# A change to a kernel

A Trainium2 kernel in raw Bass. Each change is traced through the code before it is run; then its result is given, and at the end why.

## The inputs

From the reference program:

~~~python
kernel_name = 'mk_adj_ffn_d1_adj_r2_58db5b'
~~~

The reference program's inputs, by name, type and shape:

~~~text
x: float32 [16, 512, 256]
adj: float32 [16, 512, 512]
L0_gnn_W1: float32 [512, 256]
L0_gnn_b1: float32 [512]
L0_gnn_gamma: float32 [512]
L0_gnn_beta: float32 [512]
L0_gnn_W2: float32 [256, 512]
L0_gnn_b2: float32 [256]
L0_ffn_router_w: float32 [256, 4]
L0_ffn_router_b: float32 [4]
L0_ffn_expert_w: float32 [4, 256, 256]
L0_ffn_expert_b: float32 [4, 256]
L0_ffn_out_w: float32 [256, 256]
L0_ffn_out_b: float32 [256]
L0_ffn_norm_w: float32 [256]
~~~

## The kernel

This version passes the check below. Parts that the changes do not touch are left out, as marked.

~~~python
from contextlib import ExitStack
import concourse.bass as bass
from concourse import mybir
ALU = mybir.AluOpType
ACT = mybir.ActivationFunctionType
F32 = mybir.dt.float32
F16 = mybir.dt.float16
BF16 = mybir.dt.bfloat16
I32 = mybir.dt.int32
X = mybir.AxisListType.X
P = 128
EPS_LN = 1e-5
EPS_RMS = 1e-6
XS = 2.0 ** 11
# ... lines 15 to 18 left out
def build(nc, x, adj, adjt, wrow, w1t, b1, gamma, beta, w2t, b2, rw, rb, ew, eb, ow, ob, nw, out):
    N, C, D = x.shape[0], adj.shape[1], x.shape[3]
    DH = w1t.shape[1]
    NE = ew.shape[1]
    CT, KD, KH = C // P, D // P, DH // P
    CG = 2
    assert (C, D, DH, NE) == (512, 256, 512, 4)
    with ExitStack() as ctx:
        def sb(name, shape, dt):
            return ctx.enter_context(nc.sbuf_tensor(name, shape, dt))
        def sem(name):
            return ctx.enter_context(nc.semaphore(name))
        bank = [ctx.enter_context(nc.psum_tensor(f"bank{i}", [P, 512], F32)) for i in range(8)]
        A1_BANK, D_BANK, A2_BANK, DEG_BANK = (0, 3), 2, (4, 1), 7
        DEG = slice(64, 64 + CT)
        A3_BANK, HNT_BANK, V_BANK, U_BANK, B3_BANK = (0, 3, 4, 1), (2, 0, 2, 0), (1, 2), (3, 4), (1, 2)
        XT_BANK, R_BANK, E_BANK, O_BANK = (5, 6), 7, (5, 6, 7, 5, 6, 7, 5, 6), (6, 7)
        MT_BANK, MB_BANK = 2, (3, 4, 3, 4)
# ... lines 37 to 44 left out
        ewh, ewl = sb("ewh", [P, KD, NE * D], F16), sb("ewl", [P, KD, NE * D], F16)
        owh, owl = sb("owh", [P, KD, D], F16), sb("owl", [P, KD, D], F16)
        rwh, rwl = sb("rwh", [P, KD, NE], F16), sb("rwl", [P, KD, NE], F16)
        gam, bet = sb("gam", [P, KH], F32), sb("bet", [P, KH], F32)
        b1b = sb("b1b", [P, DH], F32)
        nwb = sb("nwb", [P, D], F32)
        rbb = sb("rbb", [P, CT, NE], F32)
        ebcol = sb("ebcol", [P, NE * D // P], F32)
# ... lines 53 to 67 left out
        ksc = sb("ksc", [P, 8], F32)
        ident = sb("ident", [P, P], F32)
        ident16 = sb("ident16", [P, P], F16)
        one16 = sb("one16", [P, 1], F16)
        epsln, epsrms = sb("epsln", [P, CT], F32), sb("epsrms", [P, CT], F32)
        mhalf, mone = sb("mhalf", [P, CT], F32), sb("mone", [P, CT], F32)
        tri = sb("tri", [P, CT, NE, NE], F32)
        sel = sb("sel", [P, NE, P], F16)
# ... lines 76 to 78 left out
        xin = sb("xin", [P, CT, D], F32)
# ... lines 80 to 87 left out
        xn = sb("xn", [P, CT, D], F32)
        xsh, xsl = sb("xsh", [P, CT, D], F16), sb("xsl", [P, CT, D], F16)
        xb = sb("xb", [P, CT, D], F32)
# ... lines 91 to 103 left out
        x1 = sb("x1", [P, CT, D], F32)
# ... lines 105 to 107 left out
        x2 = sb("x2", [P, CT, D], F32)
        x2o = sb("x2o", [P, CT, D], F32)
        xth, xtl = sb("xth", [P, KD, C], F16), sb("xtl", [P, KD, C], F16)
        spare, spare_p = sb("spare", [P, 1], F32), sb("spare_p", [P, 1], F32)
        lg = sb("lg", [P, CT, NE], F32)
        ldf, tie, beat = (sb(n, [P, CT, NE, NE], F32) for n in ("ldf", "tie", "beat"))
        rank, lsel, arg, th, wt, mask = (sb(n, [P, CT, NE], F32) for n in ("rank", "lsel", "arg", "th", "wt", "mask"))
        lsum = sb("lsum", [P, CT], F32)
        silu = sb("silu", [P, 4, 512], F32)
        m16 = sb("m16", [P, CT, P], F16)
        mt16 = sb("mt16", [P, C], F16)
        comb = sb("comb", [P, KD, C], F32)
        cth, ctl = sb("cth", [P, KD, C], F16), sb("ctl", [P, KD, C], F16)
        y = sb("y", [P, CT, D], F32)
        ysq = sb("ysq", [P, D], F32)
        yms, yme, yrr = (sb(n, [P, CT], F32) for n in ("yms", "yme", "yrr"))
        yf = sb("yf", [P, CT, D], F32)
# ... lines 125 to 128 left out
        table_set, a_abs, b_abs, c_abs, a_hi, b_hi, c_hi = (
            sem(n) for n in ("table_set", "a_abs", "b_abs", "c_abs", "a_hi", "b_hi", "c_hi"))
        own, a_mag, b_mag, c_mag = (sem(n) for n in ("own", "a_mag", "b_mag", "c_mag"))
        a_scale, b_scale, c_scale = (sem(n) for n in ("a_scale", "b_scale", "c_scale"))
        a_lo, b_lo, c_lo, vb_dn = (sem(n) for n in ("a_lo", "b_lo", "c_lo", "vb_dn"))
        bw_rdy = sem("bw_rdy")
        x_in, adj_in, adjt_in, x1_st, out_st = sem("x_in"), sem("adj_in"), sem("adjt_in"), sem("x1_st"), sem("out_st")
        deg_rdy, a3_rdy, hnt_rdy = sem("deg_rdy"), sem("a3_rdy"), sem("hnt_rdy")
        a1_rdy, a2_rdy, v_rdy, u_rdy, b3_rdy = (sem(n) for n in ("a1_rdy", "a2_rdy", "v_rdy", "u_rdy", "b3_rdy"))
        xt_rdy, o_rdy = sem("xt_rdy"), sem("o_rdy")
        d_rdy, lg_rdy, mt_rdy = sem("d_rdy"), sem("lg_rdy"), sem("mt_rdy")
        mb_rdy = sem("mb_rdy")
        e_rdy = sem("e_rdy")
        a1_hi, relu_dn, hn_dn, hnt_hi, u_hi, x2_dn, sq_dn, xn_dn = (
            sem(n) for n in ("a1_hi", "relu_dn", "hn_dn", "hnt_hi", "u_hi", "x2_dn", "sq_dn", "xn_dn"))
        a2_hi, v_hi, xt_hi, ct_hi = (sem(n) for n in ("a2_hi", "v_hi", "xt_hi", "ct_hi"))
        xs_hi, th_dn, mt_cp = sem("xs_hi"), sem("th_dn"), sem("mt_cp")
        silu_dn = sem("silu_dn")
        h_made, ht_made, xs_lo, xstat, lg_dn, arg_dn, mask_dn = (
            sem(n) for n in ("h_made", "ht_made", "xs_lo", "xstat", "lg_dn", "arg_dn", "mask_dn"))
        d_step = sem("d_step")
        r_step = sem("r_step")
        a1_lo, z_dn, hbn_dn, hstat, hnt_lo, u_lo, x1_dn, ybn_dn, xbn_dn, yf_dn = (
            sem(n) for n in ("a1_lo", "z_dn", "hbn_dn", "hstat", "hnt_lo", "u_lo", "x1_dn", "ybn_dn", "xbn_dn", "yf_dn"))
# ... lines 153 to 172 stand in the diff
            sp.dma_start(wf[:, :, :], wrow).then_inc(wrow_in, 16)
            sp.dma_start(xin[:, :, :], x[0]).then_inc(x_in, 16)
            for dst, src in ((bet[:, :], beta), (gam[:, :], gamma),
                             (w2f[:, :, :], w2t.rearrange("(k p) f -> p k f", p=P))):
                sp.dma_start(dst, src).then_inc(b_in, 16)
            sp.dma_start(adjin[:, :, :], adj[0].rearrange("(t p) e -> p t e", p=P)).then_inc(adj_in, 16)
            for dst, src in ((w1f[:, :, :], w1t.rearrange("(k p) h -> p k h", p=P)),
                             (b1b[:, :], b1.to_broadcast([P, DH]))):
                sp.dma_start(dst, src).then_inc(a_in, 16)
            sp.dma_start(adjtin[:, :, :], adjt[0].rearrange("(t p) c -> p t c", p=P)).then_inc(adjt_in, 16)
            for dst, src in (
                (ewf[:, :, :].rearrange("p k (e h) -> p k e h", e=NE), ew.rearrange("(k p) e h -> p k e h", p=P)),
                (owf[:, :, :], ow.rearrange("(k p) h -> p k h", p=P)),
                (rwf[:, :, :], rw.rearrange("(k p) e -> p k e", p=P)),
                (ebcol[:, :], eb),
                (nwb[:, :], nw.to_broadcast([P, D])), (rbb[:, 0, :], rb.to_broadcast([P, NE])),
            ):
                sp.dma_start(dst, src).then_inc(c_in, 16)
            def body(sp, g, conv, ffn, late, prep):
                if prep:
                    sp.wait_ge(xn_dn, 4 * g + 4)
                    sp.dma_start(xin[:, :, :], x[g + 1]).then_inc(x_in, 16)
                    sp.wait_ge(h_made, g + 1)
                    sp.dma_start(adjin[:, :, :], adj[g + 1].rearrange("(t p) e -> p t e", p=P)).then_inc(adj_in, 16)
                    sp.wait_ge(ht_made, g + 1)
                    sp.dma_start(adjtin[:, :, :], adjt[g + 1].rearrange("(t p) c -> p t c", p=P)).then_inc(adjt_in, 16)
                if ffn:
                    f = g - 1
                    sp.wait_ge(x1_dn, 4 * f + 4)
                    sp.dma_start(out[f], x1[:, :, :]).then_inc(x1_st, 16)
                if conv:
                    sp.wait_ge(xn_dn, 4 * g + 4)
                    sp.dma_start(xb[:, :, :], xn[:, :, :]).then_inc(xn_kept, 16)
                if conv and not ffn:
                    sp.wait_ge(vb_dn, 1)
                    for part in range(3):
                        sp.dma_start(vbias[32 * part:32 * part + 1, :], vbparts[:, part, :]).then_inc(vb_row, 16)
                if ffn:
# ... lines 211 to 218 stand in the diff
            nc.gpsimd.memset(epsln[:, :], EPS_LN).then_inc(tables, 1)
            nc.gpsimd.memset(mhalf[:, :], -0.5).then_inc(tables, 1)
            nc.gpsimd.memset(mone[:, :], -1.0).then_inc(tables, 1)
            nc.gpsimd.memset(ident16[:, :], 0.0).then_inc(tables, 1)
            nc.gpsimd.memset(ident[:, :], 0.0).then_inc(tables, 1)
            nc.gpsimd.memset(tri[:, :, :, :], 1.0).then_inc(tables, 1)
            nc.gpsimd.memset(epsrms[:, :], EPS_RMS).then_inc(tables, 1)
            nc.gpsimd.memset(mags[:, :], 0.0).then_inc(tables, 1)
            nc.gpsimd.memset(ones4[:, :], 1.0).then_inc(tables, 1)
            nc.gpsimd.memset(ones[:, :], 1.0).then_inc(tables, 1)
            nc.gpsimd.memset(sel[:, :, :], 0.0).then_inc(tables, 1)
            nc.gpsimd.memset(vbias[:, :], 0.0).then_inc(tables, 1)
            nc.gpsimd.memset(m16[:, :, :], 0.0).then_inc(tables, 1)
            nc.gpsimd.memset(one16[:, :], 1.0).then_inc(tables, 1)
            gp.wait_ge(tables, 14)
            for m in (ident16, ident):
                gp.affine_select(out=m[:, :], in_=m[:, :], compare_op=ALU.not_equal, fill=1.0, base=0,
                                 pattern=[[-1, P]], channel_multiplier=1).then_inc(tables, 1)
            gp.affine_select(out=tri[:, :, :, :], in_=tri[:, :, :, :], compare_op=ALU.is_gt, fill=0.0, base=0,
                             pattern=[[0, CT], [1, NE], [-1, NE]], channel_multiplier=0).then_inc(tables, 1)
            for i, part in enumerate((0, NE)):
                gp.wait_ge(tables, 17 + i)
                gp.affine_select(out=sel[:, :, :], in_=sel[:, :, :], compare_op=ALU.not_equal, fill=1.0, base=-part,
# ... lines 242 to 250 left out
            ALL = slice(0, CT)
            def split_w():
# ... lines 253 to 258 left out
                gp.wait_ge(wp_dn, 3)
                tt(wr2[:, :, :], wr1[:, :, :], wparts[:, :, :, 1], ALU.subtract).then_inc(wp_dn, 1)
                gp.wait_ge(wp_dn, 4)
                nc.gpsimd.tensor_copy(wparts[:, :, :, 2], wr2[:, :, :]).then_inc(wp_dn, 1)
                gp.wait_ge(wp_dn, 5)
            def prep_x(g, again=True):
                if again:
                    gp.wait_ge(d_rdy, g)
                root(xstat, xmv, xve, xrs, xnm, xnb, xrs_st, g, 4, 0, ALL, 1, 1)
                if not again:
                    split_w()
                nc.gpsimd.tensor_copy(wcur[:, :, :], wparts[:, g, :, :]).then_inc(w_cur, 1)
            def add_x(g):
                gp.wait_ge(xn_kept, 16 * g + 16)
                gp.dma_start(xb[:, :, :], x[g], accum_op=ALU.add).then_inc(xb_x, 16)
            def add_b2(g):
                gp.wait_ge(xb_x, 16 * g + 16)
                tt(spare_p[:, :], mone[:, 0:1], mone[:, 0:1], ALU.mult)
                gp.dma_start(xb[:, :, :], b2, accum_op=ALU.add).then_inc(xb_dn, 16)
            def add_x2(f):
                gp.wait_ge(x2_dn, 4 * f + 4)
# ... lines 280 to 296 stand in the diff
                    add_x2(f)
                if conv and ffn:
                    add_x(g)
                if conv:
                    for t in range(CT):
                        root(hstat, hmv, hve, hrs, hnm, hnb, hrs_st, g, 16, 4 * t, slice(t, t + 1), 4, t + 1)
                    if not ffn:
# ... lines 304 to 320 stand in the diff
            def prep_x(g, tiles, again=True):
                if tiles[0] == 0:
                    act.wait_ge(xrs_st, 4 * g + 4)
                    if again:
                        act.wait_ge(xn_kept, 16 * g)
                        act.wait_ge(xs_lo, g)
                for t in tiles:
                    af(xn[:, t, :], xin[:, t, :], ACT.Identity, bias=xnb[:, t:t + 1],
                       scale=xrs[:, t:t + 1]).then_inc(xn_dn, 1)
            def prep_x_hi(g, again=True):
                act.wait_ge(xn_dn, 4 * g + 4)
                if again:
                    act.wait_ge(a1_rdy, 2 * g)
                af(xsh[:, :, :], xn[:, :, :], ACT.Copy, scale=XS).then_inc(xs_hi, 1)
            act.wait_ge(tables, 1)
            af(ysq[:, 0:1], epsln[:, 0:1], ACT.Silu).then_inc(table_set, 1)
            def flat3(t):
                return t[:, :, :].rearrange("p k n -> p (k n)")
            def setup_abs_a():
                act.wait_ge(a_in, 32)
                af(absbuf[:, 0, :], flat3(w1f), ACT.Abs).then_inc(a_abs, 1)
# ... lines 342 to 363 left out
            def expert(act, f, i):
# ... lines 365 to 367 left out
                af(silu[:, i % 4, :], bank[E_BANK[i]][:, :], ACT.Silu, bias=ebcol[:, i:i + 1],
                   scale=ksc[:, 2:3]).then_inc(silu_dn, 1)
# ... lines 370 to 375 left out
            def norm_h(act, g, t):
                act.wait_ge(hrs_st, 16 * g + 4 * t + 4)
                af(hn[:, t, :], r[:, t, :], ACT.Identity, bias=hnb[:, t:t + 1],
                   scale=hrs[:, t:t + 1]).then_inc(hn_dn, 1)
# ... lines 380 to 390 left out
            def squares(act, f, j):
                act.wait_ge(y_dn, 2 * f + j + 1)
                for t in range(CG * j, CG * j + CG):
                    if t > 0:
                        act.wait_ge(sq_dn, 4 * f + t)
                    af(ysq[:, :], y[:, t, :], ACT.Square, scale=D ** -0.5, accum_out=yms[:, t:t + 1]).then_inc(sq_dn, 1)
# ... lines 397 to 402 left out
            def x2_part(act, f, j):
                act.wait_ge(yrs_st, 8 * f + 4 * j + 4)
                for t in range(CG * j, CG * j + CG):
                    af(x2[:, t, :], x1[:, t, :], ACT.Identity, bias=ynb[:, t:t + 1],
                       scale=yrs[:, t:t + 1]).then_inc(x2_dn, 1)
            def body(act, g, conv, ffn, late, prep):
# ... lines 409 to 494 left out
                if conv:
                    v_part(act, g, 1)
                if conv:
                    for e in range(CT):
                        if e % CG == 0:
                            act.wait_ge(u_rdy, 2 * g + e // CG + 1)
                        af(uh[:, e, :], bank[U_BANK[e // CG]][:, D * (e % CG):D * (e % CG) + D], ACT.Copy,
                           scale=be[:, e:e + 1]).then_inc(u_hi, 1)
                if conv and not ffn:
# ... lines 504 to 513 stand in the diff
            TT, TS, STT = v.tensor_tensor, v.tensor_scalar, v.scalar_tensor_tensor
            count = [0]
            def done(ins):
                count[0] += 1
# ... lines 518 to 524 stand in the diff
                    dve.wait_ge(u_rdy, 2 * g)
                TS(h16[:, :, :], adjin[:, :, :], 0.0, None, ALU.not_equal).then_inc(h_made, 1)
            def prep_ht(g):
                dve.wait_ge(adjt_in, 16 * g + 16)
                TS(ht16[:, :, :], adjtin[:, :, :], 0.0, None, ALU.not_equal).then_inc(ht_made, 1)
            def prep_x_stats(g):
                dve.wait_ge(x_in, 16 * g + 16)
                for t in range(CT):
                    v.bn_stats(xbn[:, t, :], xin[:, t, :]).then_inc(xbn_dn, 1)
            def prep_x_aggr(g, again=True):
# ... lines 535 to 538 left out
                for t in range(CT):
                    ins = v.bn_aggr(xmv[:, t, :], xbn[:, t, :])
                ins.then_inc(xstat, 1)
            def prep_x_lo(g):
                dve.wait_ge(xs_hi, g + 1)
                STT(xsl[:, :, :], xn[:, :, :], XS, xsh[:, :, :], ALU.mult, ALU.subtract).then_inc(xs_lo, 1)
# ... lines 545 to 586 left out
            def setup_bias(src, n, col, scale, parts, s_dn):
                done(TS(bval[:, 0:n], src[:, :], wsc[:, col:col + 1], scale, ALU.mult, ALU.mult))
                for part in range(3):
                    ins = v.tensor_copy(parts[:, part, :], bval[:, 0:n])
# ... lines 591 to 655 left out
            def y_part(f, j):
                dve.wait_ge(o_rdy, 2 * f + j + 1)
                if j == 0:
                    dve.wait_ge(x2o_dn, 16 * f + 16)
                s = slice(CG * j, CG * j + CG)
                STT(y[:, s, :], bank[O_BANK[j]][:, :].rearrange("p (t d) -> p t d", t=CG), ksc[:, 3:4], x2o[:, s, :],
                    ALU.mult, ALU.add).then_inc(y_dn, 1)
            def a1_part(g, j):
                dve.wait_ge(a1_hi, 4 * g + CG * j + CG)
                for e in range(CG * j, CG * j + CG):
                    STT(a1l[:, e, :], bank[A1_BANK[j]][:, D * (e % CG):D * (e % CG) + D], be[:, e:e + 1], a1h[:, e, :],
                        ALU.mult, ALU.subtract).then_inc(a1_lo, 1)
            def d_vector(g):
                dve.wait_ge(d_rdy, g + 1)
                v.reduce_sum(dsum[:, :], bank[D_BANK][:, 0:CT * 4].rearrange("p (t w) -> p t w", w=4)[:, :, 0:3],
                             X).then_inc(d_step, 1)
                dve.wait_ge(d_step, 6 * g + 1)
                TS(dclip[:, :], dsum[:, :], 1.2e-38, None, ALU.max).then_inc(d_step, 1)
                dve.wait_ge(d_step, 6 * g + 2)
                v.reciprocal(drec[:, :], dclip[:, :]).then_inc(d_step, 1)
                dve.wait_ge(d_step, 6 * g + 3)
                STT(dn[:, :], dsum[:, :], 0.0, drec[:, :], ALU.is_gt, ALU.mult).then_inc(d_step, 1)
                dve.wait_ge(d_step, 6 * g + 4)
                TS(dna[:, :], dn[:, :], ksc[:, 0:1], None, ALU.mult).then_inc(d_step, 1)
            def route(f):
                dve.wait_ge(lg_rdy, f + 1)
                STT(lg[:, :, :], bank[R_BANK][:, 0:CT * NE].rearrange("p (t e) -> p t e", e=NE), ksc[:, 4:5],
                    rbb[:, :, :], ALU.mult, ALU.add).then_inc(lg_dn, 1)
                dve.wait_ge(lg_dn, f + 1)
# ... lines 685 to 693 stand in the diff
                STT(lsel[:, :, :], rank[:, :, :], 1.5, lg[:, :, :], ALU.is_lt, ALU.mult).then_inc(r_step, 1)
                dve.wait_ge(r_step, 9 * f + 5)
                v.reduce_sum(lsum[:, :], lsel[:, :, :], X).then_inc(r_step, 1)
                dve.wait_ge(r_step, 9 * f + 6)
                STT(arg[:, :, :], lsum[:, :].unsqueeze(2).to_broadcast([P, CT, NE]), -0.5, lg[:, :, :],
                    ALU.mult, ALU.add).then_inc(arg_dn, 1)
            def make_mask(f):
                dve.wait_ge(th_dn, f + 1)
                TS(wt[:, :, :], th[:, :, :], 0.5, 0.5, ALU.mult, ALU.add).then_inc(r_step, 1)
                dve.wait_ge(r_step, 9 * f + 7)
                STT(mask[:, :, :], rank[:, :, :], 1.5, wt[:, :, :], ALU.is_lt, ALU.mult).then_inc(r_step, 1)
                dve.wait_ge(r_step, 9 * f + 8)
                v.tensor_copy(m16[:, :, 0:NE], mask[:, :, :]).then_inc(r_step, 1)
                dve.wait_ge(r_step, 9 * f + 9)
                TT(m16[:, :, NE:2 * NE], mask[:, :, :], m16[:, :, 0:NE], ALU.subtract).then_inc(mask_dn, 1)
            def finish(q, tiles, last, again):
                if again and tiles[0] == 0:
                    dve.wait_ge(out_st, 32 * q)
                for t in tiles:
                    dve.wait_ge(rr_st, 2 * q + (4 if last and t >= CG else 2))
                    STT(yf[:, t, :], y[:, t, :], yrr[:, t:t + 1], nwb[:, :], ALU.mult, ALU.mult).then_inc(yf_dn, 1)
            def x1_half(g, j, again):
                if j == 0:
                    dve.wait_ge(xb_dn, 16 * g + 16)
                    dve.wait_ge(d_step, 6 * g + 6)
                    if again:
                        dve.wait_ge(x1_st, 16 * g)
                dve.wait_ge(b3_rdy, 2 * g + j + 1)
                for t in range(CG * j, CG * j + CG):
                    STT(x1[:, t, :], bank[B3_BANK[j]][:, D * (t % CG):D * (t % CG) + D],
                        dnb[:, t:t + 1], xb[:, t, :], ALU.mult, ALU.add).then_inc(x1_dn, 1)
            def stats_x1(g, j):
                for t in range(CG * j, CG * j + CG):
                    dve.wait_ge(x1_dn, 4 * g + t + 1)
                    v.bn_stats(ybn[:, t, :], x1[:, t, :]).then_inc(ybn_dn, 1)
                dve.wait_ge(ybn_dn, 4 * g + CG * j + CG)
                v.memset(spare[:, :], 0.0)
                for t in range(CG * j, CG * j + CG):
                    ins = v.bn_aggr(ymv[:, t, :], ybn[:, t, :])
                ins.then_inc(ystat, 1)
# ... lines 734 to 738 left out
            def body(dve, g, conv, ffn, late, prep):
# ... lines 740 to 851 left out
                if conv:
                    hnt_part(g, 3)
                    if not ffn:
                        largest(c_turn, slice(EX, RW + 1), 2, c_top)
                    v_part(g, 0)
                    if not ffn:
                        prep_x_stats(g + 1)
                        prep_x_aggr(g + 1)
                if ffn:
                    ct_part(f, 0)
                    ct_part(f, 1)
                if conv:
                    v_part(g, 1)
                    if not ffn:
# ... lines 866 to 872 stand in the diff
                        if e % CG == 0:
# ... lines 874 to 886 stand in the diff
            def three(outp, lh, ll, rh, rl, first, last):
                mm(outp, lh, rh, start=first, stop=False)
                mm(outp, lh, rl, start=False, stop=False)
                return mm(outp, ll, rh, start=False, stop=last)
            def beta_w2():
                pe.wait_ge(b_in, 48)
                for m in range(D // P):
                    for k in range(KH):
                        ins = mm(bank[6][:, m:m + 1], w2f[:, k, :].rearrange("p (n m) -> p m n", m=D // P)[:, m, :], bet[:, k:k + 1],
                                 start=(k == 0), stop=(k == KH - 1))
                ins.then_inc(bw_rdy, 1)
            def turn_mags(s_mag, cols, i, s_turn):
                pe.wait_ge(s_mag, 1)
                nc.tensor.transpose(bank[5][0:cols.stop - cols.start, P * i:P * i + P], mags[:, cols],
                                    ident[:, :]).then_inc(s_turn, 1)
            def spread_max(s_top, n, i, s_max):
                pe.wait_ge(s_top, 1)
                mm(bank[5][:, 384 + 8 * i:384 + 8 * i + n], ones4[0:n, :], topd[0:n, i, 0:n],
                   start=True, stop=True).then_inc(s_max, 1)
            def expert_half(f, i):
                if i == 2:
                    pe.wait_ge(lg_dn, f + 1)
                if i >= 3:
                    pe.wait_ge(silu_dn, 8 * f + i - 2)
                for k in range(KD):
                    ins = three(bank[E_BANK[i]][:, :], ewh[:, k, P * i:P * i + P], ewl[:, k, P * i:P * i + P],
                                xth[:, k, :], xtl[:, k, :], k == 0, k == KD - 1)
                ins.then_inc(e_rdy, 1)
            def transposed_mask(f):
                pe.wait_ge(mask_dn, f + 1)
                for t in range(CT):
                    ins = nc.tensor.transpose(bank[MT_BANK][:, 0:256].bitcast(F16)[:, P * t:P * t + P],
# ... lines 919 to 928 left out
            def transposed_h(g, t):
# ... lines 930 to 932 left out
                for k in range(KH):
                    ins = nc.tensor.transpose(bank[HNT_BANK[t]][:, P * k:P * k + P], hn[:, t, P * k:P * k + P], ident[:, :])
                ins.then_inc(hnt_rdy, 1)
            def v_tile(g, t):
# ... lines 937 to 941 left out
                for k in range(KH):
                    ins = three(b, hnth[:, t, P * k:P * k + P], hntl[:, t, P * k:P * k + P], w2h[:, k, :], w2l[:, k, :],
# ... lines 944 to 946 left out
            def out_product(f, j):
                pe.wait_ge(ct_lo, 2 * f + j + 1)
                for t in range(CG * j, CG * j + CG):
                    b = bank[O_BANK[j]][:, D * (t % CG):D * (t % CG) + D]
                    for k in range(KD):
                        ins = three(b, cth[:, k, P * t:P * t + P], ctl[:, k, P * t:P * t + P], owh[:, k, :], owl[:, k, :],
                                    k == 0, k == KD - 1)
                ins.then_inc(o_rdy, 1)
            def incidence(g, banks, weights, hi, lo, s_lo, per, s_rdy):
                def part(e, ks):
                    b = bank[banks[e // CG]][:, D * (e % CG):D * (e % CG) + D]
                    for k in ks:
                        mm(b, weights[:, k, P * e:P * e + P], hi[:, k, :], start=(k == 0), stop=False)
                        ins = mm(b, weights[:, k, P * e:P * e + P], lo[:, k, :], start=False, stop=(k == CT - 1))
                    return ins
# ... lines 962 to 982 left out
            def body(pe, g, conv, ffn, late, prep):
                f = g - 1
                if conv:
# ... lines 986 to 1013 left out
                    for t in range(CT):
                        for k in range(CT):
                            ins = mm(bank[D_BANK][:, 4 * t:4 * t + 3], ht16[:, k, P * t:P * t + P], wcur[:, k, :],
# ... lines 1017 to 1023 left out
                if ffn:
                    for j in range(2):
                        pe.wait_ge(x2_dn, 4 * f + CG * j + CG)
                        for k in range(KD):
                            for t in range(CG):
                                ins = nc.tensor.transpose(bank[XT_BANK[j]][:, 256 * k + P * t:256 * k + P * t + P],
# ... lines 1030 to 1035 left out
                if ffn:
# ... lines 1037 to 1039 left out
                    for t in range(CT):
                        for k in range(KD):
                            ins = three(bank[R_BANK][:, NE * t:NE * t + NE], xth[:, k, P * t:P * t + P],
# ... lines 1043 to 1048 left out
                if conv:
                    if not ffn:
                        pe.wait_ge(a_lo, 1)
                    for t in range(CT):
                        for k in range(KD):
                            if t == 0:
                                pe.wait_ge(a2_lo, 2 * g + k + 1)
                            ins = three(bank[A3_BANK[t]][:, :], a2h[:, k, P * t:P * t + P], a2l[:, k, P * t:P * t + P],
# ... lines 1057 to 1079 left out
                    pe.wait_ge(vb_row, 48)
                if conv:
                    v_tile(g, 0)
                    transposed_h(g, 2)
                    v_tile(g, 1)
                    transposed_h(g, 3)
                    v_tile(g, 2)
                if conv:
                    if not ffn:
                        turn_mags(c_mag, slice(EX, RW + 1), 2, c_turn)
# ... lines 1090 to 1105 stand in the diff
    import concourse.bacc as bacc
    from concourse.bass_utils import run_bass_kernel_spmd
    def arr(a):
        return np.ascontiguousarray(a)
    def by_partition(a):
        return arr(a.reshape(n, c // P, P, d).transpose(0, 2, 1, 3))
    def repeated(a):
        return arr(np.broadcast_to(np.asarray(a).reshape(1, 1, d), (P, c // P, d)))
    x, adj = np.asarray(x), np.asarray(adj)
    n, c, d = x.shape
# ... lines 1116 to 1142 left out
~~~

## The check

Each version is built for the chip and then run in the instruction-level simulator with its race detector on. The run must end, and the outputs must be finite and agree with the reference within bounds. A version can fail by a data race, a semaphore race, a deadlock, NaN or inf, wrong values, a read of memory that it has not written, or a refusal by the build. The simulator fills memory that was never written with NaN and refuses most reads of bytes that still belong to an earlier tile.

## Change 1, to the kernel above

~~~diff
--- before.py
+++ after.py
@@ -153,20 +153,25 @@
         ystat, be_max, be_dn = sem("ystat"), sem("be_max"), sem("be_dn")
         a2_lo, v_lo, xt_lo, ct_lo, y_dn = (sem(n) for n in ("a2_lo", "v_lo", "xt_lo", "ct_lo", "y_dn"))
         comb_st = sem("comb_st")
+        last_ob, last_sum, last_y, last_w, last_dn, last_st = (
+            sem(n) for n in ("last_ob", "last_sum", "last_y", "last_w", "last_dn", "last_st"))
         xrs_st, yrs_st = sem("xrs_st"), sem("yrs_st")
         hrs_st = sem("hrs_st")
         rr_st = sem("rr_st")
         xn_kept, xb_x, xb_dn = sem("xn_kept"), sem("xb_x"), sem("xb_dn")
         w_cur, x2o_set, x2o_dn = sem("w_cur"), sem("x2o_set"), sem("x2o_dn")
-        def steps(eng, body):
+        LAST = N - 1
+        def silu_e(e):
+            return silu[:, 2 * (e % 2):2 * (e % 2) + 2, :]
+        T_E, T_XT, T_R, T_MB, T_O, T_ROW = (1, 2, 5), (5, 0), (3, 4), ((6, 7), (0, 3)), (6, 7, 4, 5), CG * P
+        def steps(eng, body, tail):
             body(eng, 0, conv=True, ffn=False, late=False, prep=True)
             body(eng, 1, conv=True, ffn=True, late=False, prep=True)
             body(eng, 2, conv=True, ffn=True, late=True, prep=True)
             with eng.Fori(3, N - 1) as g:
                 body(eng, g, conv=True, ffn=True, late=True, prep=True)
             body(eng, N - 1, conv=True, ffn=True, late=True, prep=False)
-            body(eng, N, conv=False, ffn=True, late=True, prep=False)
-            body(eng, N + 1, conv=False, ffn=False, late=True, prep=False)
+            tail(eng)
         block = ctx.enter_context(nc.Block())
         @block.sync
         def _(sp):
@@ -211,8 +216,17 @@
                     if late:
                         sp.wait_ge(y_dn, 2 * f)
                     sp.dma_start(x2o[:, :, :], ob).then_inc(x2o_set, 16)
-            steps(sp, body)
-            sp.wait_ge(out_st, 32 * N)
+            def tail(sp):
+                sp.wait_ge(xn_dn, 4 * N)
+                sp.dma_start(xin[:, :, :], ob).then_inc(last_ob, 16)
+                sp.wait_ge(last_dn, CG)
+                sp.dma_start(out[LAST][:, 0:CG, :], xn[:, 0:CG, :]).then_inc(last_st, 16)
+                for t in range(CG, CT):
+                    sp.wait_ge(last_dn, t + 1)
+                    sp.dma_start(out[LAST][:, t:t + 1, :], xn[:, t:t + 1, :]).then_inc(last_st, 16)
+            steps(sp, body, tail)
+            sp.wait_ge(out_st, 32 * LAST)
+            sp.wait_ge(last_st, 16 * (1 + CG))
         @block.gpsimd
         def _(gp):
             tt = nc.gpsimd.tensor_tensor
@@ -280,17 +294,23 @@
                 gp.wait_ge(x2o_set, 16 * f + 16)
                 tt(spare_p[:, :], mone[:, 0:1], mone[:, 0:1], ALU.mult)
                 gp.dma_start(x2o[:, :, :], x2[:, :, :], accum_op=ALU.add).then_inc(x2o_dn, 16)
+            def roots_y(f, s, k):
+                gp.wait_ge(sq_dn, 4 * f + s.stop)
+                tt(yme[:, s], yms[:, s], epsrms[:, s], ALU.add).then_inc(rr_st, 1)
+                gp.wait_ge(rr_st, 2 * f + k + 1)
+                tt(yrr[:, s], yme[:, s], mhalf[:, s], ALU.pow).then_inc(rr_st, 1)
+            def add_yf(q, j):
+                s = slice(CG * j, CG * j + CG)
+                gp.wait_ge(yf_dn, 4 * q + CG * j + CG)
+                if j == 0:
+                    gp.wait_ge(x1_st, 16 * q + 16)
+                gp.dma_start(out[q][:, s, :], yf[:, s, :], accum_op=ALU.add).then_inc(out_st, 16)
             prep_x(0, again=False)
             def body(gp, g, conv, ffn, late, prep):
                 f, q = g - 1, g - 2
                 if late:
                     for j in range(2):
-                        s = slice(CG * j, CG * j + CG)
-                        gp.wait_ge(yf_dn, 4 * q + CG * j + CG)
-                        if j == 0:
-                            gp.wait_ge(x1_st, 16 * q + 16)
-                        gp.dma_start(out[q][:, s, :], yf[:, s, :],
-                                     accum_op=ALU.add).then_inc(out_st, 16)
+                        add_yf(q, j)
                 if prep and ffn:
                     prep_x(g + 1)
                 if ffn:
@@ -304,17 +324,28 @@
                         add_x(g)
                         prep_x(g + 1)
                     add_b2(g)
-                if ffn:
-                    for j in range(1 if conv else 2):
-                        s = ALL if conv else slice(CG * j, CG * j + CG)
-                        gp.wait_ge(sq_dn, 4 * f + s.stop)
-                        tt(yme[:, s], yms[:, s], epsrms[:, s], ALU.add).then_inc(rr_st, 1)
-                        gp.wait_ge(rr_st, 2 * f + 2 * j + 1)
-                        tt(yrr[:, s], yme[:, s], mhalf[:, s], ALU.pow).then_inc(rr_st, 1)
+                if ffn and prep:
+                    roots_y(f, ALL, 0)
                 if conv:
                     for j in range(2):
                         root(ystat, ymv, yve, yrs, ynm, ynb, yrs_st, g, 8, 4 * j, slice(CG * j, CG * j + CG), 2, j + 1)
-            steps(gp, body)
+            def tail(gp):
+                gp.wait_ge(x2_dn, 4 * LAST + 4)
+                gp.wait_ge(last_ob, 16)
+                tt(spare_p[:, :], mone[:, 0:1], mone[:, 0:1], ALU.mult)
+                gp.dma_start(xin[:, :, :], x2[:, :, :], accum_op=ALU.add).then_inc(x2o_dn, 16)
+                roots_y(LAST - 1, ALL, 0)
+                for j in range(2):
+                    add_yf(LAST - 1, j)
+                s = slice(0, T_ROW)
+                for e in range(1, NE):
+                    gp.wait_ge(comb_st, 7 * LAST + e + 1)
+                    if e > 1:
+                        gp.wait_ge(last_sum, e - 1)
+                    tt(comb[:, :, s], comb[:, :, s], silu_e(e)[:, :, s], ALU.add).then_inc(last_sum, 1)
+                for j in range(2):
+                    roots_y(LAST, slice(CG * j, CG * j + CG), 2 * j)
+            steps(gp, body, tail)
         @block.scalar
         def _(act):
             af = nc.scalar.activation
@@ -504,10 +535,67 @@
                     prep_x(g + 1, range(CT))
                     prep_x_hi(g + 1)
                     setup_hi(c_scale, ((rwf, rwh, RW), (owf, owh, OW)), c_hi)
-                if ffn:
+                if ffn and prep:
                     squares(act, f, 0)
                     squares(act, f, 1)
-            steps(act, body)
+            def last_experts(act, h, e):
+                c = slice(T_ROW * h, T_ROW * h + T_ROW)
+                act.wait_ge(e_rdy, 8 * LAST + 4 * h + e + 1)
+                if e >= 2:
+                    if h == 0:
+                        act.wait_ge(comb_st, 7 * LAST + 1)
+                        if e == 3:
+                            act.wait_ge(last_sum, 1)
+                    else:
+                        act.wait_ge(comb_st, 7 * LAST + 4 + (1 if e == 2 else 3))
+                for m in range(2):
+                    i = 2 * e + m
+                    b = bank[T_E[(4 * h + e) % 3]][:, T_ROW * m:T_ROW * m + T_ROW]
+                    af(silu[:, i % 4, c], b, ACT.Silu, bias=ebcol[:, i:i + 1], scale=ksc[:, 2:3]).then_inc(silu_dn, 1)
+            def last_xt(act, h):
+                act.wait_ge(xt_rdy, 2 * LAST + h + 1)
+                af(xth[:, :, T_ROW * h:T_ROW * h + T_ROW],
+                   bank[T_XT[h]][:, :].rearrange("p (k c) -> p k c", k=KD), ACT.Copy, scale=XS).then_inc(xt_hi, 1)
+            def last_tanh(act, h):
+                s = slice(CG * h, CG * h + CG)
+                act.wait_ge(arg_dn, LAST + h + 1)
+                af(th[:, s, :], arg[:, s, :], ACT.Tanh).then_inc(th_dn, 1)
+            def last_mask(act, h):
+                act.wait_ge(mt_rdy, LAST + h + 1)
+                af(mt16[:, T_ROW * h:T_ROW * h + T_ROW], bank[T_R[h]][:, 0:P].bitcast(F16), ACT.Copy).then_inc(mt_cp, 1)
+            def last_ct(act, h):
+                if h == 0:
+                    act.wait_ge(last_sum, 3)
+                else:
+                    act.wait_ge(comb_st, 7 * LAST + 11)
+                c = slice(T_ROW * h, T_ROW * h + T_ROW)
+                af(cth[:, :, c], comb[:, :, c], ACT.Copy, scale=ksc[:, 5:6]).then_inc(ct_hi, 1)
+            def tail(act):
+                x2_part(act, LAST, 0)
+                last_xt(act, 0)
+                x2_part(act, LAST, 1)
+                last_xt(act, 1)
+                squares(act, LAST - 1, 0)
+                squares(act, LAST - 1, 1)
+                last_experts(act, 0, 0)
+                last_tanh(act, 0)
+                last_experts(act, 0, 1)
+                last_tanh(act, 1)
+                last_mask(act, 0)
+                last_experts(act, 0, 2)
+                last_experts(act, 0, 3)
+                last_mask(act, 1)
+                last_experts(act, 1, 0)
+                last_experts(act, 1, 1)
+                last_ct(act, 0)
+                last_experts(act, 1, 2)
+                last_experts(act, 1, 3)
+                last_ct(act, 1)
+                for t in range(CT):
+                    act.wait_ge(last_y, t + 1)
+                    act.wait_ge(sq_dn, 4 * LAST + t)
+                    af(ysq[:, :], y[:, t, :], ACT.Square, scale=D ** -0.5, accum_out=yms[:, t:t + 1]).then_inc(sq_dn, 1)
+            steps(act, body, tail)
         @block.vector
         def _(dve):
             v = nc.vector
@@ -518,7 +606,7 @@
                 ins.then_inc(own, 1)
                 dve.wait_ge(own, count[0])
             def flat(t):
-                return t[:, :, :, :].rearrange("p t e j -> p (t e j)")
+                return t.rearrange("p t e j -> p (t e j)")
             def prep_h(g, again=True):
                 dve.wait_ge(adj_in, 16 * g + 16)
                 if again:
@@ -685,9 +773,9 @@
                 TT(ldf[:, :, :, :], lg[:, :, :].unsqueeze(2).to_broadcast([P, CT, NE, NE]),
                    lg[:, :, :].unsqueeze(3).to_broadcast([P, CT, NE, NE]), ALU.subtract).then_inc(r_step, 1)
                 dve.wait_ge(r_step, 9 * f + 1)
-                STT(flat(tie), flat(ldf), 0.0, flat(tri), ALU.is_ge, ALU.mult).then_inc(r_step, 1)
+                STT(flat(tie[:, :, :, :]), flat(ldf[:, :, :, :]), 0.0, flat(tri[:, :, :, :]), ALU.is_ge, ALU.mult).then_inc(r_step, 1)
                 dve.wait_ge(r_step, 9 * f + 2)
-                STT(flat(beat), flat(ldf), 0.0, flat(tie), ALU.is_gt, ALU.max).then_inc(r_step, 1)
+                STT(flat(beat[:, :, :, :]), flat(ldf[:, :, :, :]), 0.0, flat(tie[:, :, :, :]), ALU.is_gt, ALU.max).then_inc(r_step, 1)
                 dve.wait_ge(r_step, 9 * f + 3)
                 v.reduce_sum(rank[:, :, :], beat[:, :, :, :], X).then_inc(r_step, 1)
                 dve.wait_ge(r_step, 9 * f + 4)
@@ -866,7 +954,7 @@
                         setup_scale_c()
                 if prep and ffn:
                     prep_x_lo(g + 1)
-                if ffn:
+                if ffn and prep:
                     y_part(f, 0)
                 if conv:
                     for e in range(CT):
@@ -874,13 +962,111 @@
                             dve.wait_ge(u_hi, 4 * g + e + CG)
                         STT(ul[:, e, :], bank[U_BANK[e // CG]][:, D * (e % CG):D * (e % CG) + D],
                             be[:, e:e + 1], uh[:, e, :], ALU.mult, ALU.subtract).then_inc(u_lo, 1)
-                if ffn:
+                if ffn and prep:
                     y_part(f, 1)
                 if prep:
                     prep_h(g + 1)
                     if not ffn:
                         prep_x_lo(g + 1)
-            steps(dve, body)
+            def last_route(h):
+                s = slice(CG * h, CG * h + CG)
+                step = 9 * LAST + 6 * h
+                dve.wait_ge(lg_rdy, LAST + h + 1)
+                STT(lg[:, s, :], bank[T_R[h]][:, 0:CG * NE].rearrange("p (t e) -> p t e", e=NE), ksc[:, 4:5],
+                    rbb[:, s, :], ALU.mult, ALU.add).then_inc(lg_dn, 1)
+                dve.wait_ge(lg_dn, LAST + h + 1)
+                TT(ldf[:, s, :, :], lg[:, s, :].unsqueeze(2).to_broadcast([P, CG, NE, NE]),
+                   lg[:, s, :].unsqueeze(3).to_broadcast([P, CG, NE, NE]), ALU.subtract).then_inc(r_step, 1)
+                dve.wait_ge(r_step, step + 1)
+                STT(flat(tie[:, s, :, :]), flat(ldf[:, s, :, :]), 0.0, flat(tri[:, s, :, :]), ALU.is_ge, ALU.mult).then_inc(r_step, 1)
+                dve.wait_ge(r_step, step + 2)
+                STT(flat(beat[:, s, :, :]), flat(ldf[:, s, :, :]), 0.0, flat(tie[:, s, :, :]), ALU.is_gt, ALU.max).then_inc(r_step, 1)
+                dve.wait_ge(r_step, step + 3)
+                v.reduce_sum(rank[:, s, :], beat[:, s, :, :], X).then_inc(r_step, 1)
+                dve.wait_ge(r_step, step + 4)
+                STT(lsel[:, s, :], rank[:, s, :], 1.5, lg[:, s, :], ALU.is_lt, ALU.mult).then_inc(r_step, 1)
+                dve.wait_ge(r_step, step + 5)
+                v.reduce_sum(lsum[:, s], lsel[:, s, :], X).then_inc(r_step, 1)
+                dve.wait_ge(r_step, step + 6)
+                STT(arg[:, s, :], lsum[:, s].unsqueeze(2).to_broadcast([P, CG, NE]), -0.5, lg[:, s, :],
+                    ALU.mult, ALU.add).then_inc(arg_dn, 1)
+            def last_mask(h):
+                s = slice(CG * h, CG * h + CG)
+                step = 9 * LAST + 6 + 3 * h
+                dve.wait_ge(th_dn, LAST + h + 1)
+                TS(wt[:, s, :], th[:, s, :], 0.5, 0.5, ALU.mult, ALU.add).then_inc(r_step, 1)
+                dve.wait_ge(r_step, step + 7)
+                STT(mask[:, s, :], rank[:, s, :], 1.5, wt[:, s, :], ALU.is_lt, ALU.mult).then_inc(r_step, 1)
+                dve.wait_ge(r_step, step + 8)
+                v.tensor_copy(m16[:, s, 0:NE], mask[:, s, :]).then_inc(r_step, 1)
+                dve.wait_ge(r_step, step + 9)
+                TT(m16[:, s, NE:2 * NE], mask[:, s, :], m16[:, s, 0:NE], ALU.subtract).then_inc(mask_dn, 1)
+            def last_xt(h):
+                c = slice(T_ROW * h, T_ROW * h + T_ROW)
+                dve.wait_ge(xt_hi, 2 * LAST + h + 1)
+                STT(xtl[:, :, c], bank[T_XT[h]][:, :].rearrange("p (k c) -> p k c", k=KD), XS, xth[:, :, c],
+                    ALU.mult, ALU.subtract).then_inc(xt_lo, 1)
+            def last_weigh(h, e):
+                c = slice(T_ROW * h, T_ROW * h + T_ROW)
+                m = bank[T_MB[h][e // 2]][:, T_ROW * (e % 2):T_ROW * (e % 2) + T_ROW]
+                dve.wait_ge(mb_rdy, 4 * LAST + 4 * h + 2 * (e // 2) + 2)
+                dve.wait_ge(silu_dn, 8 * LAST + 8 * h + 2 * e + 2)
+                dst = comb if e == 0 else silu_e(e)
+                TT(dst[:, :, c], silu_e(e)[:, :, c], m.unsqueeze(1).to_broadcast([P, KD, T_ROW]),
+                   ALU.mult).then_inc(comb_st, 1)
+            def last_add(e):
+                c = slice(T_ROW, 2 * T_ROW)
+                dve.wait_ge(comb_st, 7 * LAST + 4 + 2 * e)
+                TT(comb[:, :, c], comb[:, :, c], silu_e(e)[:, :, c], ALU.add).then_inc(comb_st, 1)
+            def last_ct(h):
+                c = slice(T_ROW * h, T_ROW * h + T_ROW)
+                dve.wait_ge(ct_hi, 2 * LAST + h + 1)
+                STT(ctl[:, :, c], comb[:, :, c], ksc[:, 5:6], cth[:, :, c], ALU.mult, ALU.subtract).then_inc(ct_lo, 1)
+            def last_sum_y(h):
+                s = slice(CG * h, CG * h + CG)
+                dve.wait_ge(o_rdy, 2 * LAST + h + 1)
+                if h == 0:
+                    dve.wait_ge(x2o_dn, 16 * LAST + 16)
+                for t in range(CG * h, CG * h + CG):
+                    STT(y[:, t, :], bank[T_O[t]][:, 0:D], ksc[:, 3:4], xin[:, t, :], ALU.mult, ALU.add).then_inc(last_y, 1)
+                dve.wait_ge(last_y, CG * h + CG)
+                TT(xb[:, s, :], y[:, s, :], nwb[:, :].unsqueeze(1).to_broadcast([P, CG, D]), ALU.mult).then_inc(last_w, 1)
+            def last_out(h):
+                dve.wait_ge(last_w, h + 1)
+                dve.wait_ge(rr_st, 2 * LAST + 2 * h + 2)
+                for t in range(CG * h, CG * h + CG):
+                    STT(xn[:, t, :], xb[:, t, :], yrr[:, t:t + 1], x1[:, t, :], ALU.mult, ALU.add).then_inc(last_dn, 1)
+            def tail(dve):
+                x1_half(LAST, 0, True)
+                stats_x1(LAST, 0)
+                x1_half(LAST, 1, True)
+                stats_x1(LAST, 1)
+                y_part(LAST - 1, 0)
+                y_part(LAST - 1, 1)
+                last_xt(0)
+                last_xt(1)
+                last_route(0)
+                last_route(1)
+                last_mask(0)
+                last_mask(1)
+                finish(LAST - 1, (0, 1), False, True)
+                finish(LAST - 1, (2, 3), False, False)
+                for e in range(NE):
+                    last_weigh(0, e)
+                last_weigh(1, 0)
+                last_weigh(1, 1)
+                last_add(1)
+                last_ct(0)
+                last_weigh(1, 2)
+                last_add(2)
+                last_weigh(1, 3)
+                last_add(3)
+                last_sum_y(0)
+                last_ct(1)
+                last_out(0)
+                last_sum_y(1)
+                last_out(1)
+            steps(dve, body, tail)
         @block.tensor
         def _(pe):
             mm = nc.tensor.matmul
@@ -1090,16 +1276,96 @@
                     v_tile(g, 3)
                     if not ffn:
                         spread_max(c_top, 4, 2, c_max)
-                if ffn:
+                if ffn and prep:
                     out_product(f, 0)
                 if conv:
                     incidence(g, U_BANK, h16, vh, vl, v_lo, 2, u_rdy)
-                if ffn:
+                if ffn and prep:
                     out_product(f, 1)
                 if conv:
                     incidence(g, B3_BANK, ht16, uh, ul, u_lo, 4, b3_rdy)
+            def last_turn(h):
+                pe.wait_ge(x2_dn, 4 * LAST + CG * h + CG)
+                for k in range(KD):
+                    for t in range(CG):
+                        ins = nc.tensor.transpose(bank[T_XT[h]][:, 256 * k + P * t:256 * k + P * t + P],
+                                                  x2[:, CG * h + t, P * k:P * k + P], ident[:, :])
+                ins.then_inc(xt_rdy, 1)
+            def last_router(h):
+                pe.wait_ge(xt_lo, 2 * LAST + h + 1)
+                for t in range(CG):
+                    for k in range(KD):
+                        c = slice(T_ROW * h + P * t, T_ROW * h + P * t + P)
+                        ins = three(bank[T_R[h]][:, NE * t:NE * t + NE], xth[:, k, c], xtl[:, k, c], rwh[:, k, :],
+                                    rwl[:, k, :], k == 0, k == KD - 1)
+                ins.then_inc(lg_rdy, 1)
+            def last_experts(h, e):
+                u = 4 * h + e
+                c = slice(T_ROW * h, T_ROW * h + T_ROW)
+                if u < 3:
+                    pe.wait_ge(x1_dn, 4 * N)
+                else:
+                    pe.wait_ge(silu_dn, 8 * LAST + 2 * (u - 3) + 2)
+                for m in range(2):
+                    i = 2 * e + m
+                    b = bank[T_E[u % 3]][:, T_ROW * m:T_ROW * m + T_ROW]
+                    for k in range(KD):
+                        ins = three(b, ewh[:, k, P * i:P * i + P], ewl[:, k, P * i:P * i + P], xth[:, k, c], xtl[:, k, c],
+                                    k == 0, k == KD - 1)
+                ins.then_inc(e_rdy, 1)
+            def last_turn_mask(h):
+                pe.wait_ge(mask_dn, LAST + h + 1)
+                for t in range(CG):
+                    ins = nc.tensor.transpose(bank[T_R[h]][:, 0:P].bitcast(F16)[:, P * t:P * t + P],
+                                              m16[:, CG * h + t, :], ident16[:, :])
+                ins.then_inc(mt_rdy, 1)
+            def last_rows(h):
+                pe.wait_ge(mt_cp, LAST + h + 1)
+                if h == 0:
+                    pe.wait_ge(y_dn, 2 * LAST)
+                for e in range(NE):
+                    mm(bank[T_MB[h][e // 2]][:, T_ROW * (e % 2):T_ROW * (e % 2) + T_ROW], sel[:, e, :],
+                       mt16[:, T_ROW * h:T_ROW * h + T_ROW], start=True, stop=True).then_inc(mb_rdy, 1)
+            def last_out(h):
+                def part(first):
+                    for t in range(CG):
+                        b = bank[T_O[CG * h + t]][:, 0:D]
+                        c = slice(T_ROW * h + P * t, T_ROW * h + P * t + P)
+                        for k in range(KD):
+                            if first:
+                                mm(b, cth[:, k, c], owh[:, k, :], start=(k == 0), stop=False)
+                                mm(b, cth[:, k, c], owl[:, k, :], start=False, stop=False)
+                            else:
+                                ins = mm(b, ctl[:, k, c], owh[:, k, :], start=False, stop=(k == KD - 1))
+                    if not first:
+                        ins.then_inc(o_rdy, 1)
+                pe.wait_ge(ct_hi, 2 * LAST + h + 1)
+                part(True)
+                pe.wait_ge(ct_lo, 2 * LAST + h + 1)
+                part(False)
+            def tail(pe):
+                out_product(LAST - 1, 0)
+                out_product(LAST - 1, 1)
+                last_turn(0)
+                last_turn(1)
+                last_router(0)
+                last_experts(0, 0)
+                last_experts(0, 1)
+                last_router(1)
+                last_experts(0, 2)
+                last_turn_mask(0)
+                last_experts(0, 3)
+                last_rows(0)
+                last_turn_mask(1)
+                last_experts(1, 0)
+                last_rows(1)
+                last_experts(1, 1)
+                last_experts(1, 2)
+                last_experts(1, 3)
+                last_out(0)
+                last_out(1)
             pe.wait_ge(tables, 19)
-            steps(pe, body)
+            steps(pe, body, tail)
 def kernel(x, adj, L0_gnn_W1, L0_gnn_b1, L0_gnn_gamma, L0_gnn_beta, L0_gnn_W2, L0_gnn_b2, L0_ffn_router_w,
            L0_ffn_router_b, L0_ffn_expert_w, L0_ffn_expert_b, L0_ffn_out_w, L0_ffn_out_b, L0_ffn_norm_w):
     import numpy as np
~~~

### Trace

1. The hunks, in order.
 - Declarations: six `last_*` semaphores, `silu_e`, the `T_*` bank tables; `steps` replaces bodies N and N+1 with `tail`.
 - SP: `ob` goes to `xin`; `xn` goes to `out[LAST]` in three stores.
 - GpSimd: `roots_y`, `add_yf`; the tail adds `x2` into `xin` and sums `comb`.
 - ScalarE: last squares of body N-1 move to the tail; half-width experts, tanh, mask, ct.
 - VectorE: `flat` takes an AP; `y_part` of body N-1 moves to the tail; split route, mask, weigh, output.
 - TensorE: `out_product` of body N-1 moves to the tail; split products.

 Write L = N-1.

2. Do the split counters keep their bases? `comb_st` has base 7L. `last_weigh(0, e)` gives +1 to +4. Then weigh(1,0) is +5, weigh(1,1) +6, add(1) +7, weigh(1,2) +8, add(2) +9, weigh(1,3) +10, add(3) +11. `last_add(e)` waits for 4 + 2e = 6, 8, 10, exactly its weigh. ScalarE `last_ct(1)` waits for +11. `rr_st`: `roots_y(L-1, ALL, 0)` ends at 2L; the last halves wait for 2L+1 and 2L+3, and `last_out` for 2L+2 and 2L+4. `silu_dn` for u=3 waits 8L+2 and for u=7 waits 8L+10, the two increments of unit u-3. `mb_rdy` waits are 4L+2, 4L+4, 4L+6, 4L+8, each covering both rows of a bank. These agree.

3. Is a `silu` slot overwritten early? Left half, e=2 writes slots 0,1 after `comb_st` 7L+1, the read of e=0. Left e=3 writes slots 2,3 after `last_sum` 1, GpSimd's read of e=1. Right e=2 waits for 7L+5, right e=3 for 7L+7, which is add(1). The first left writes follow `squares(act, LAST - 1, 1)`, whose `y_dn` follows the previous combination. Closed.

4. PSUM banks.
 - Turns use 5 and 0. Bank 5 was an expert bank; `out_product` waits on `ct_lo`, after those reads. Bank 0 held `hnt`; its lo half fed V before this point.
 - Routers use 3 and 4, read as U by ScalarE and VectorE; incidence B3 consumed `u_lo` first.
 - Experts use 1 and 2 after `x1_dn` 4N, and 5 after `xt_lo` 2L+1 in `last_router(0)`.
 - Rows use 6 and 7 after `y_dn` 2L; then 0 after `xt_lo` 2L+2 and 3 after `mt_cp`.
 - Outputs use 6, 7 after `ct_hi` 2L+1, which follows `last_sum` 3 and all left weighs; then 4 after `mt_cp` L+2 and 5 after `comb_st` +11.

 In `last_out` two groups stay open together, but in different banks, so the Trainium skill's PSUM rule that a first matmul clears its whole bank does no harm. Two groups in an expert bank run one after the other. Sizes: 2 × 256 fp32 fill one bank; the fp16 mask view is 256 elements.

5. Could the queues block each other? ScalarE's left e=2 needs weigh(0,0), which follows `finish(LAST - 1, ...)`, which needs `rr_st` 2L from GpSimd, which needs `squares(L-1)`, earlier on ScalarE. GpSimd first needs `x2_dn` 4L+4, given before those squares, and `last_ob`, which needs only `xn_dn` 4N. Mask 1 on ScalarE follows left e=3, which needs `last_sum` 1; GpSimd reaches that after `add_yf`, whose `yf_dn` precedes the weighs. TensorE `last_rows(1)` then gets `mt_cp` L+2. VectorE `last_ct(0)` needs ScalarE's ct(0), before right e=2. No cycle.

6. Reused buffers. `xin` receives `ob` after all `xn_dn`, so both readers are done; its add waits for `last_ob` 16. `xb` is rewritten after `stats_x1` waited for `x1_dn`. `xn` was read by the keep DMA (through `xb_dn`), by `xsh` and by `xsl`. `y` is rewritten after `finish(L-1)`, whose `rr_st` implies the squares. `yrr` is rewritten after `sq_dn`, which follows `last_y`. `out[LAST]` has no other writer, because body N's `x1` store and body N+1's accumulating stores of `yf` are gone. Its stores reach 48 on `last_st`, as waited.

7. Which waits moved with `y_part(LAST - 1, 0)`? It holds `dve.wait_ge(x2o_dn, 16 * f + 16)`, f = L-1. Before, ScalarE's squares(L-1) followed that wait through `y_dn` and stood before `x2_part(L)`. Now `x2_part(act, LAST, 0)` comes first and waits only for `yrs_st` 8L+4. Does that cover the DMA reading `x2` in `add_x2(L-1)`? `yrs_st` follows `ystat`, `x1_half(LAST)` and `xb_dn` 16L+16. That DMA follows `gp.wait_ge(xb_x, 16 * g + 16)`, the full completion of `add_x(L)`, issued from GpSimd after `add_x2(L-1)`. So the only link is two DMAs of one GpSimd queue, later completion implying earlier reading.

8. Testing that link: the Trainium skill's DMA page states that within one queue of one SDMA engine a completed later descriptor guarantees an earlier one finished reading, and that on SWDGE all 16 engines post the increment as a strongly ordered write. Both DMAs are 128-partition transfers, so the read of `x2` has ended. Whether the race detector grants that order is not shown.

9. The same link governs `x2o_dn`. `y_part(L-1, 0)` waits for 16L while the tail's DMA can raise the count toward 16L+16. That DMA is issued after `x2_dn` 4L+4, hence after step 7's `xb_x`; strongly ordered increments on all 16 engines mean the earlier share had landed. The order again rests on the queue rather than on a semaphore wait for `x2o_dn`.

10. Legality: GpSimd's new `tt` operands are `comb` and `silu`, both SBUF. VectorE takes one PSUM input per instruction. The `flat` slices over `s` are contiguous. `th`, `arg`, `lg` halves are written before they are read.

11. Weighing: counts, banks and queue order close. The riskiest access is `x2_part(LAST)` over the in-flight read of `x2`, closed by `xb_x` 16L+16 if same-queue order counts. If it does not, a data race on `x2` is met first. The forecast leans to a pass, with real doubt.

Verdict before the run: it passes the check (chance of passing: 62 in 100).

### Result

The version passed the check.

## Why change 1 passed

A near version failed with a data race:

~~~text
PsumBankConflict: PSUM bank conflict (core 0): DVE READ(bank6) and the earlier PE WRITE(bank6) both use PSUM bank 6, partitions 0-31, and nothing orders them: the earlier instruction is PE instruction #5554 and engine DVE is only synchronized with PE instructions through #5553.
Prior Instruction I-4474 :  PE Matmult out=[dt.float32@bank6_set+256:[[512, 128], [1, 256]]] in=[dt.float16@mt16_set:[[512, 128], [1, 256]], dt.float16@sel_set+128:[[512, 128], [1, 128]]] start_tensor_calc=True stop_tensor_calc=True tile_size=(128, 128) tile_position=(0, 0)  update:S[mb_rdy]++1
[cut]
~~~

From that version to this one (the hunks that bear on the fault; 6 others are left out):

~~~diff
--- before.py
+++ after.py
@@ -1008,5 +1010,5 @@
                 c = slice(T_ROW * h, T_ROW * h + T_ROW)
                 m = bank[T_MB[h][e // 2]][:, T_ROW * (e % 2):T_ROW * (e % 2) + T_ROW]
-                dve.wait_ge(mb_rdy, 4 * LAST + 4 * h + e + 1)
+                dve.wait_ge(mb_rdy, 4 * LAST + 4 * h + 2 * (e // 2) + 2)
                 dve.wait_ge(silu_dn, 8 * LAST + 8 * h + 2 * e + 2)
                 dst = comb if e == 0 else silu_e(e)
~~~

The version holds because each weighing waits until both mask rows of its PSUM bank are written. `last_rows` puts two matmuls in a bank: e = 0 and 1 in bank 6, e = 2 and 3 in bank 7. The wait is `dve.wait_ge(mb_rdy, 4 * LAST + 4 * h + 2 * (e // 2) + 2)`. For h = 0 it asks for 4L+2, 4L+2, 4L+4, 4L+4 (L = LAST).

The near version waited for `4 * LAST + 4 * h + e + 1`. For e = 0 that is 4L+1, met by the first row alone, while the second matmul still writes the other half. The message shows this: the PE write starts at `bank6_set+256` and updates `mb_rdy`, and VectorE "is only synchronized with PE instructions through #5553", one before #5554. The write reads `sel_set+128`, so it is the e = 1 row. The cut text does not print the VectorE instruction, but `last_weigh(0, 0)` is the read of bank 6 whose wait stops one row short of it; `last_weigh(0, 1)` waited for 4L+2.

The deciding rule is in the message and in the Trainium skill's PSUM page: two engines may not use one bank and quadrant at once, even at disjoint columns. By the formula, e = 2 of the left half and e = 0 of the right half had the same fault; not run separately. For e = 2 of the right half the old count was also one row short, but with the printed TensorE order its `silu_dn` wait covers the rows, because `last_experts(1, 2)` follows `last_rows(1)`.

The two versions also differ in six hunks that are not printed; the printed one alone removes the fault that the message reports.

The trace in hindsight. The forecast was right. Step 2 decided it: "each covering both rows of a bank" is the true reason, though the collision it prevents is never named there.

Step 7 stands as far as the printed lines show. Body L has `prep=False`, so `if ffn and prep` skips the squares there, and no printed ScalarE wait replaces them before `x2_part(act, LAST, 0)`. Left-out lines of the ScalarE and VectorE bodies may hold another link.

Steps 3, 4 and 6 lean partly on left-out lines for the earlier readers of `silu`, bank 0 and `xn`.

The pass settles the doubt of steps 8 and 9 for the simulator's checker only, not for the chip.

To carry over. When two matmuls that each increment a semaphore write column halves of one PSUM bank in the same quadrants, and the later one does not itself wait for the read, check that a reader on another engine waits for the later one's count, or for something that covers it, even if it reads only the first half.
